# Graph neural network stack with edge aggregation and per-relation mean layers

A Trainium2 kernel in raw Bass, and a series of changes to it. Each change is traced through the code, then its result is given.

Each engine has its own instruction block, and explicit semaphores order every hand-over between engines. In the relational layer GpSimd gathers 128 edge rows per round by indirect DMA, VectorE builds one-hot rows from `code_r`, and TensorE multiplies the two in `scatter` into three rotating PSUM pairs, from which VectorE accumulates window sums of 64 nodes by 8 relations into `sums`. Between those rounds, `between(t)` on TensorE and VectorE uses banks 6 and 7 to bound weight norms and derive the scales and weight splits. TensorE's `turn_rows` transposes the scaled sums, ScalarE writes a high part and VectorE the low remainder into `rowT`, and three products of the parts give the hidden rows. A second scatter over `table2` is folded to nodes by matmuls with `place`.

## The inputs

The reference program's inputs, by name, type and shape:

~~~text
x: float32 [3125, 128]
src: int32 [100000]
dst: int32 [100000]
edge_type_8: int32 [100000]
L0_gnn_W1: float32 [128, 128]
L0_gnn_b1: float32 [128]
L0_gnn_g1: float32 [128]
L0_gnn_beta1: float32 [128]
L0_gnn_W2: float32 [128, 128]
L0_gnn_b2: float32 [128]
L0_gnn_g2: float32 [128]
L0_gnn_beta2: float32 [128]
L0_gnn_W3: float32 [128, 128]
L0_gnn_b3: float32 [128]
L0_gnn_g3: float32 [128]
L0_gnn_beta3: float32 [128]
L1_gnn_W: float32 [128, 128]
L1_gnn_b: float32 [128]
L2_gnn_eps: float32 [1]
L2_gnn_W1: float32 [128, 128]
L2_gnn_b1: float32 [128]
L2_gnn_g1: float32 [128]
L2_gnn_beta1: float32 [128]
L2_gnn_W2: float32 [128, 128]
L2_gnn_b2: float32 [128]
L2_gnn_g2: float32 [128]
L2_gnn_beta2: float32 [128]
L3_gnn_W1: float32 [8, 128, 256]
L3_gnn_root1: float32 [128, 256]
L3_gnn_b1: float32 [256]
L3_gnn_W2: float32 [8, 256, 128]
L3_gnn_root2: float32 [256, 128]
L3_gnn_b2: float32 [128]
~~~

## The kernel

This version passes the check below. Parts that the changes do not touch are left out, as marked.

~~~python
from contextlib import ExitStack
import concourse.bass as bass
from concourse import mybir
ALU = mybir.AluOpType
ACT = mybir.ActivationFunctionType
AX = mybir.AxisListType
F32 = mybir.dt.float32
F16 = mybir.dt.float16
I32 = mybir.dt.int32
U32 = mybir.dt.uint32
P = 128
EPS = 1e-5
REL = 8
WA, WA_LOG2, GA = 8, 3, 2
WR, WR_LOG2 = 64, 6
REGS = 32
ACT_SHARE = (4, 9)
AHEAD = 4
FX = 1024.0
class Mark:
    def __init__(self, sem):
        self.sem, self.n = sem, 0
    def up(self, by=1):
        self.n += by
        return self.n
# ... lines 26 to 43 left out
def gnn_stack(nc, io, out):
    N, D = io["x"].shape
    E = io["src"].shape[0]
    NB = -(-N // P)
    NP = NB * P
    FULL = N // P
    TAILN = N - FULL * P
    T = -(-E // P)
    TB = -(-T // P)
    TFULL = (E // P) // P
    TROWS = E // P - TFULL * P
    TREST = E - (E // P) * P
    TLAST = T - TFULL * P
    JA = T + -(-N // WA) - 1
    JR = T + -(-N // WR) - 1
    H = io["L3_gnn_W1"].shape[2]
    HB = H // P
    CH = 512
    NCH = -(-NP // CH)
    chunk = [(c * CH, min(CH, NP - c * CH)) for c in range(NCH)]
    quads = [range(b, min(b + 4, NB)) for b in range(0, NB, 4)]
    NQ = len(quads)
    G = WR * REL // P
    GN = P // REL
    NW4 = NB * P // WR
    WPB = P // WR
    RR = REL + 1
    GB = WPB * G
    ctx = ExitStack()
    with ctx:
        def sem(name):
            return ctx.enter_context(nc.semaphore(name))
        def sb(name, shape, dt, where=None):
            return (where or ctx).enter_context(nc.sbuf_tensor(name, shape, dt))
        pair = [ctx.enter_context(nc.psum_tensor(f"banks{i}", [P, 2 * CH], F32)) for i in range(4)]
# ... lines 79 to 95 left out
        scr_w = nc.dram_tensor("scr_windows", [1, JR], I32, kind="Internal").ap()
        scr_i = nc.dram_tensor("scr_index", [P, 2, JR], I32, kind="Internal").ap()
        scr_c = nc.dram_tensor("scr_code", [P, JR], F32, kind="Internal").ap()
        table1 = nc.dram_tensor("table1", [NP, 2 * D], F16, kind="Internal").ap()
        table2 = nc.dram_tensor("table2", [NP * REL, 2 * D], F16, kind="Internal").ap()
        ROW_NAMES = ["L0_gnn_b1", "L0_gnn_g1", "L0_gnn_beta1", "L0_gnn_b2", "L0_gnn_g2", "L0_gnn_beta2",
                     "L0_gnn_b3", "L0_gnn_g3", "L0_gnn_beta3", "L1_gnn_b", "L3_gnn_b2"]
        ROW = {name: rows[:, k, :] for k, name in enumerate(ROW_NAMES)}
        COL_NAMES = ["L2_gnn_b1", "L2_gnn_g1", "L2_gnn_beta1", "L2_gnn_b2", "L2_gnn_g2", "L2_gnn_beta2"]
        COL = {name: colp[:, k:k + 1] for k, name in enumerate(COL_NAMES)}
# ... lines 106 to 138 left out
        S_LO, S_HI, TYPE, D_LO, D_HI, TILE = 0, 1, 2, (3, 5), (4, 6), 7
        piece = carve([P, 8, TB, P // 2], F16)
        NPICK = 5
# ... lines 142 to 149 left out
        LG = 2 * GA
        NLO, NHI, NST = 4, 8, 2
        AHEAD_LO, AHEAD_HI = 2, 6
        NC = NB * WA * GA
        NG_LO = JA // LG
# ... lines 155 to 169 left out
        W_NAMES = ["L0_gnn_W1", "L0_gnn_W2", "L0_gnn_W3", "L1_gnn_W", "L2_gnn_W1", "L2_gnn_W2"]
        WT = {name: weights[:, k, :] for k, name in enumerate(W_NAMES)}
# ... lines 172 to 174 left out
        NG = 6
        NPAIR = 3
# ... lines 177 to 207 left out
        PRODUCTS = ((1, 0), (0, 1), (0, 0))
# ... lines 209 to 216 left out
        PARAMS = 16 * (len(ROW_NAMES) + len(COL_NAMES) + HB + 1)
# ... lines 218 to 246 left out
        PICKS = [(1, a0, min(CH, JR - a0)) for a0 in range(0, JR, CH)]
        NREL = len(PICKS)
        PICKS += [(0, a0, min(CH, JA - a0)) for a0 in range(0, JA, CH)]
        SUMS_OF = ({0: [S_LO], 1: [S_HI], 2: [D_LO[0], D_HI[0]], 3: [TILE]},
                   {0: [S_LO, S_HI], 1: [TYPE], 2: [D_LO[1], D_HI[1]], 3: [TILE]})
        def by_act(g):
            return g * ACT_SHARE[0] % ACT_SHARE[1] < ACT_SHARE[0]
# ... lines 254 to 257 left out
        TURNS = [turn_table(NB, 0), turn_table(NB, 18)]
        AGG = {"L0_1": 0, "L0_2": 1, "L0_3": 2, "L1": 3, "L2": 4}
        EVEN = -(-NCH // 2)
        ODD = NCH // 2
        def flip(v, n):
            return v[:, 0:n * P].rearrange("p (n q) -> p n q", q=P)
        def bcast(row, n):
            return row.unsqueeze(1).broadcast_to([P, n, D])
        def percol(col):
            return col.unsqueeze(2).broadcast_to([P, col.shape[1], D])
        SQUARES = []
# ... lines 269 to 274 left out
        NB_ODD, NB_EVEN = NB // 2, NB - NB // 2
        NORM_ACT_LAST = 2 * NB_ODD + 3 * NB_ODD
        NORM_DVE_LAST = 2 * NB_EVEN + NB + 3 * NB_EVEN
        block = ctx.enter_context(nc.Block())
        @block.sync
        def _(e):
# ... lines 281 to 305 left out
            e.dma_start(win[:, :], scr_w).then_inc(list_in, 16)
            e.dma_start(w1_r[:, 0:REL, :], io["L3_gnn_W1"].rearrange("r k o -> k r o")).then_inc(l3_in, 16)
            e.dma_start(w1_r[:, REL, :], io["L3_gnn_root1"]).then_inc(l3_in, 16)
            for h in range(HB):
                e.dma_start(w2_r[:, h, 0:REL, :],
                            io["L3_gnn_W2"][:, h * P:h * P + P, :].rearrange("r k o -> k r o")).then_inc(l3_in, 16)
            e.dma_start(w2_r[:, :, REL, :], io["L3_gnn_root2"].rearrange("(h k) o -> k h o", k=P)).then_inc(l3_in, 16)
            for i, quad in enumerate(quads):
                q0, q1 = quad[0], quad[-1] + 1
# ... lines 315 to 339 left out
        def _(e):
# ... lines 341 to 371 left out
                def count(b):
                    last = [p for p in pieces if p["i"] == b][-1]["row_done"]
                    e.wait_ge(back_act[t], last["act"])
                    if last["dve"]:
                        e.wait_ge(back_dve[t], last["dve"])
                    for h in range(NB):
                        m = e.matmul(bank[7][:, b:b + 1], adj[:, h, b * P:b * P + P], ones16[:, :],
                                     start=(h == 0), stop=(h == NB - 1))
                    if b == NB - 1:
                        m.then_inc(counted[t], 1)
# ... lines 382 to 415 left out
            def project(a, W):
                for i, quad in enumerate(quads):
                    if i % 2:
                        e.wait_ge(z_dve, ODD * a + i // 2 + 1)
                    else:
                        e.wait_ge(z_act, EVEN * a + i // 2 + 1)
                    for b in quad:
                        m = e.matmul(bank[i][:, b % 4 * P:b % 4 * P + P], zT[:, b * P:b * P + P], W, start=True, stop=True)
                    m.then_inc(projected, 1)
# ... lines 425 to 439 left out
            e.wait_ge(degree_read[1], 1)
            e.transpose(bank[7][:, 0:P], WT["L1_gnn_W"], ident[:, :]).then_inc(w_turned, 1)
            e.wait_ge(w_set, 1)
            project(3, weights[:, 6, :])
# ... lines 444 to 446 left out
            for layer in (1, 2):
                W = WT[f"L2_gnn_W{layer}"]
                for c, (c0, n) in enumerate(chunk):
                    if layer == 2:
                        if c % 4 == 0:
                            e.wait_ge(mlp_relu, c // 4 + 1)
                    elif c % 2:
                        e.wait_ge(z_dve, ODD * 4 + c // 2 + 1)
                    else:
# ... lines 456 to 459 left out
            for b in range(NB):
                m = e.transpose(bank[b // 4 % 7][:, b % 4 * P:b % 4 * P + P], cur[:, b * P:b * P + P], ident[:, :])
                if b % 4 == 3 or b == NB - 1:
                    m.then_inc(mlp_turned, 1)
            def scatter(which):
                base = which * JR
                for j in range(JR):
                    s = j % NG
                    uses = which * (-(-(JR - s) // NG)) + j // NG + 1
                    e.wait_ge(gathered[s], 16 * uses)
                    e.wait_ge(hot_set, base + j + 1)
                    if j >= NPAIR:
                        e.wait_ge(accumulated, base + j - NPAIR + 1)
                    ps = pair[j % NPAIR]
                    for g in range(G):
                        for q, (a, b) in enumerate([(D, 2 * D + 1), (0, D)]):
                            m = e.matmul(ps[:, g * CH // 2:g * CH // 2 + b - a], hot[:, s, g * P:g * P + P],
                                         gath[:, s, a:b], start=(q == 0), stop=(q == 1), skip_group_check=True)
                    m.then_inc(scattered, 1)
                    if which == 0 and j >= REGS:
                        between(j - REGS)
            starts = [0, RR, 14, 16, 24]
            bits = {starts[i] + p: (i, p) for i, (_, _, pieces) in enumerate(SQUARES) for p in range(len(pieces))}
            def between(t):
                if t in bits:
                    i, p = bits[t]
                    _, to, pieces = SQUARES[i]
                    if t == 0:
                        e.wait_ge(squared, 4)
                        e.wait_ge(ones_set, 1)
                    if p == 0 and i >= 2:
                        e.wait_ge(bound_set, {2: 2, 3: 1, 4: 3}[i])
                    v = pieces[p]
                    e.matmul(to[:, 0:v.shape[1]], ones_all[:, :], v, start=(p == 0), stop=(p == len(pieces) - 1),
                             skip_group_check=True).then_inc(square_sum, 1)
            def turn_rows(nb):
                g0 = nb * GB
                for h in range(2):
                    e.wait_ge(row_scaled, nb + 1)
                    if nb:
                        e.wait_ge(row_low, 2 * (nb - 1) + h + 1)
                    for q in range(4):
                        m = e.transpose(bank[h][:, q * P:q * P + P], sums_g[:, g0 + 4 * h + q, 0:D], ident[:, :])
                    m.then_inc(row_turned, 1)
                if nb:
                    e.wait_ge(x_low, nb)
                e.transpose(bank[2][:, 0:P], xres[:, nb, :], ident[:, :]).then_inc(x_turned, 1)
            def hidden(nb):
                s = nb % 2
# ... lines 509 to 512 left out
                for o in range(HB):
                    for i, (wq, zq) in enumerate(PRODUCTS):
                        for r in range(RR):
                            m = e.matmul(bank[3][:, o * P:o * P + P], w1p[:, wq, r, o * P:o * P + P], rowT[:, s, zq, r, :],
                                         start=(i == 0 and r == 0), stop=(i == 2 and r == RR - 1), skip_group_check=True)
                m.then_inc(hid_sum, 1)
            def table_rows(nb):
                s = nb % 2
                e.wait_ge(hid_low, nb + 1)
                for y in range(2):
                    if nb:
                        e.wait_ge(tab_low, 2 * (nb - 1) + y + 1)
                    for i, (hq, wq) in enumerate(PRODUCTS):
                        for k in range(HB):
                            m = e.matmul(bank[4 + y][:, :], hTp[:, s, hq, k, :],
                                         w2p[:, wq, k, 4 * y:4 * y + 4, :].rearrange("p r d -> p (r d)"),
                                         start=(i == 0 and k == 0), stop=(i == 2 and k == HB - 1))
                    m.then_inc(tab_sum, 1)
                if nb:
                    e.wait_ge(root_read, nb)
                for i, (hq, wq) in enumerate(PRODUCTS):
                    for k in range(HB):
                        m = e.matmul(bank[6][:, 0:P], hTp[:, s, hq, k, :], w2p[:, wq, k, REL, :], start=(i == 0 and k == 0),
                                     stop=(i == 2 and k == HB - 1))
                m.then_inc(root_sum, 1)
# ... lines 538 to 541 left out
            hidden(0)
            for nb in range(NB):
                if nb + 1 < NB:
                    hidden(nb + 1)
                if nb + 2 < NB:
                    turn_rows(nb + 2)
                table_rows(nb)
            e.wait_ge(tab_low, 2 * NB)
            scatter(1)
            e.wait_ge(place_set, 1)
            for nb in range(NB):
                g0, c = nb * GB, nb % 4
                e.wait_ge(row_scaled, NB + nb + 1)
                if nb >= 4:
                    e.wait_ge(place_read, nb - 3)
                for q in range(GB):
                    m = e.matmul(bank[2 * c][:, 0:D], place[:, q, :], sums_g[:, g0 + q, 0:D], start=(q == 0),
                                 stop=(q == GB - 1))
                m.then_inc(placed, 1)
        @block.gpsimd
        def _(e):
            e.memset(ident[:, :], 0.0).then_inc(const_set, 1)
            e.wait_ge(const_set, 1)
            e.affine_select(out=ident[:, :], in_=ident[:, :], compare_op=ALU.not_equal, fill=1.0, base=0,
                            pattern=[[-1, P]], channel_multiplier=1).then_inc(const_set, 1)
            e.wait_ge(const_set, 2)
            e.tensor_copy(ident16[:, :], ident[:, :]).then_inc(const_set, 1)
            e.memset(ones_row[:, :], 1.0).then_inc(const_set, 1)
            e.memset(ones16[:, :], 1.0).then_inc(const_set, 1)
            e.iota(steps[:, :], pattern=[[1, JA]], base=0, channel_multiplier=0,
                   allow_small_or_imprecise_dtypes=True).then_inc(const_set, 1)
            e.iota(tcol[:, :], pattern=[[P, TB]], base=0, channel_multiplier=1,
                   allow_small_or_imprecise_dtypes=True).then_inc(const_set, 1)
            e.memset(flat[:, plan_end:free_end], 0.0).then_inc(rest_zero, 1)
            e.wait_ge(planned, 1)
            e.wait_ge(plan_out, 48 * NREL)
            e.memset(flat[:, cut:plan_end], 0.0).then_inc(plan_zero, 1)
            e.iota(iota[:, :], pattern=[[1, NC]], base=0, channel_multiplier=0,
                   allow_small_or_imprecise_dtypes=True).then_inc(iotas_set, 1)
            e.iota(minus_iota[:, :], pattern=[[-1, P]], base=0, channel_multiplier=0,
                   allow_small_or_imprecise_dtypes=True).then_inc(iotas_set, 1)
            e.wait_ge(iotas_set, 2)
# ... lines 584 to 587 left out
                    j = g * LG + k
                    e.tensor_scalar(lo_hot[:, g % NLO, k, :], minus_iota[:, :], nlo[:, j:j + 1], None,
                                    ALU.is_equal).then_inc(low_pool, 1)
            e.wait_ge(x_top, 1)
            e.partition_all_reduce(small[:, 7:8], small[:, 6:7], P, bass.bass_isa.ReduceOp.max).then_inc(x_max, 1)
            e.wait_ge(summed, NCH * 5)
            e.memset(gath[:, :, :], 1.0).then_inc(rel_set, 1)
            e.iota(iota_r[:, :], pattern=[[1, G * P]], base=0, channel_multiplier=0,
                   allow_small_or_imprecise_dtypes=True).then_inc(rel_set, 1)
            e.memset(place[:, :, :], 1.0).then_inc(own_pool, 1)
            e.wait_ge(own_pool, 1)
            e.affine_select(out=place[:, :, :], in_=place[:, :, :], compare_op=ALU.is_ge, fill=0.0, base=0,
                            pattern=[[REL * GN, P // GN], [-REL, P]], channel_multiplier=1).then_inc(own_pool, 1)
            e.wait_ge(own_pool, 2)
            e.affine_select(out=place[:, :, :], in_=place[:, :, :], compare_op=ALU.is_ge, fill=0.0, base=REL - 1,
                            pattern=[[-REL * GN, P // GN], [REL, P]], channel_multiplier=-1).then_inc(place_set, 1)
            e.memset(ones_all[:, :], 1.0).then_inc(ones_set, 1)
            e.memset(sums[:, :, :, :], 0.0).then_inc(sums_zero, 1)
            def gather(which, table):
                base = which * JR
                for j in range(JR):
                    s = j % NG
                    if base + j >= NG:
                        e.wait_ge(scattered, base + j - NG + 1 if j >= NG else base)
                    e.indirect_dma_start(
                        gath[:, s, 0:2 * D], None, table,
                        bass.IndirectOffsetOnAxis(ap=index[:, which, j:j + 1].bitcast(U32), axis=0)).then_inc(gathered[s], 16)
# ... lines 615 to 625 left out
        def _(e):
            for k, name in enumerate(ROW_NAMES):
                e.dma_start(rows[:, k, :],
                            io[name].rearrange("(a d) -> a d", a=1).broadcast_to([P, D])).then_inc(param_in, 16)
            for k, name in enumerate(COL_NAMES):
                e.dma_start(colp[:, k:k + 1], io[name].rearrange("(d a) -> d a", a=1)).then_inc(param_in, 16)
# ... lines 632 to 634 left out
            e.dma_start(colp[:, 10:11],
                        io["L2_gnn_eps"].rearrange("(a d) -> a d", a=1).broadcast_to([P, 1])).then_inc(param_in, 16)
            dst2 = io["dst"][0:(E // P) * P].rearrange("(t e) -> t e", e=P)[:, P - 1:P]
            e.wait_ge(cleared, 4)
# ... lines 639 to 651 left out
            def distances(g, k):
                i = turn_of[g]
                if k == 0 and i >= 2:
                    e.wait_ge(low_act, i - 1)
                j = g * LG + k
                e.activation(dist[:, i % 2, k * P:(k + 1) * P], iota[:, 0:P], ACT.Abs, bias=nlo[:, j:j + 1],
                             scale=1.0).then_inc(low_dist, 1)
            def low_hots(g):
                if g >= NLO:
                    e.wait_ge(crossed, (g - NLO + 1) * LG)
                e.wait_ge(low_dist, LG * (turn_of[g] + 1))
                e.activation(lo_hot[:, g % NLO, :, :].rearrange("p k i -> p (k i)"), dist[:, turn_of[g] % 2, :], ACT.Relu,
                             bias=1.0, scale=-1.0).then_inc(low_act, 1)
# ... lines 665 to 700 left out
            def sqrt(n):
                e.wait_ge(var_set, roots.n + 1)
                e.activation(root[:, 1, 0:n], root[:, 0, 0:n], ACT.Sqrt).then_inc(root_set, 1)
                roots.up()
            def split_high(src, quad, scale):
                q0, q1 = quad[0], quad[-1] + 1
                e.activation(split[:, q0:q1, 0, :], src[:, q0:q1, :],
                             ACT.Copy if isinstance(scale, float) else ACT.Identity, scale=scale).then_inc(split_hi, 1)
                splits.up()
            def z_rows(a, unscale_):
                func = ACT.Copy if isinstance(unscale_, float) else ACT.Identity
                for c in range(0, NCH, 2):
                    c0, n = chunk[c]
                    e.wait_ge(summed, NCH * a + c + 1)
                    e.activation(zT[:, c0:c0 + n], bank[c][:, 0:n], func, scale=unscale_).then_inc(z_act, 1)
            def normalize(dst, src, quad):
                for b in quad:
                    if b % 2:
                        e.activation(dst[:, b, :], src[:, b, :], ACT.Identity, bias=nmr[:, b:b + 1],
                                     scale=rstd[:, b:b + 1]).then_inc(norm_act, 1)
                        normals.up()
# ... lines 722 to 735 left out
            def next_stream(which):
                sqrt(NB)
                e.wait_ge(normed, 4 + which)
                dves = 2 * NB_EVEN + NB + which * NB_EVEN
                for quad in quads:
                    normalize(xres, znode, quad)
                    dves += sum(b % 2 == 0 for b in quad)
                    e.wait_ge(norm_dve, dves)
                    e.wait_ge(norm_act, normals.n)
                    split_high(xres, quad, FX)
# ... lines 746 to 781 left out
            e.activation(sqb, colp[:, 8:8 + HB], ACT.Square).then_inc(squared, 1)
            e.activation(sqr.rearrange("p (h d) -> p h d", d=D), w2_r[:, :, REL, :], ACT.Square).then_inc(squared, 1)
            e.activation(sq2.rearrange("p (h c) -> p h c", h=HB), w2_r[:, :, 0:REL, :].rearrange("p h r d -> p h (r d)"),
                         ACT.Square).then_inc(squared, 1)
            e.wait_ge(bound_set, 6)
            e.activation(bound[:, 12:16], bound[:, 8:12], ACT.Sqrt).then_inc(bound_root, 1)
            e.wait_ge(scale_set, 1)
            e.activation(w1p[:, 0, :, :].rearrange("p r o -> p (r o)"), w1[:, :], ACT.Identity,
                         scale=scales[:, 0, 0:1]).then_inc(w_high, 1)
            e.wait_ge(w_low, RR)
            e.activation(w2p[:, 0, :, :, :], w2_r[:, :, :, :], ACT.Identity, scale=scales[:, 0, 2:3]).then_inc(w_high, 1)
            e.wait_ge(w_low, RR + HB * RR)
            def turn_rows(nb):
                s = nb % 2
                for h in range(2):
                    v = bank[h][:, :].rearrange("p (n r) -> p n r", r=REL)
                    hi = rowT[:, s, 0, 0:REL, h * 4 * GN:(h + 1) * 4 * GN].rearrange("p r n -> p n r")
                    e.wait_ge(row_turned, 2 * nb + h + 1)
                    if h == 0 and nb >= 2:
                        e.wait_ge(hid_sum, nb - 1)
                    e.activation(hi, v, ACT.Copy).then_inc(row_high, 1)
                e.wait_ge(x_turned, nb + 1)
                e.activation(rowT[:, s, 0, REL, :], bank[2][:, 0:P], ACT.Copy, scale=FX).then_inc(x_high, 1)
            def hidden(nb):
                s = nb % 2
                e.wait_ge(hid_sum, nb + 1)
# ... lines 808 to 816 left out
            def table_rows(nb):
                s = nb % 2
                for y in range(2):
                    rows2 = parts[:, s, 8 * y:8 * y + 8, :].rearrange("p (r q) d -> p r q d", q=2)
                    e.wait_ge(tab_sum, 2 * nb + y + 1)
                    if nb >= 2 and y == 0:
                        e.wait_ge(table2_out[s], 16 * (nb // 2))
                    e.activation(rows2[:, :, 0, :], bank[4 + y].rearrange("p (r d) -> p r d", d=D), ACT.Identity,
                                 scale=unscale[:, 2:3]).then_inc(tab_high, 1)
# ... lines 826 to 839 left out
        def _(e):
# ... lines 841 to 851 left out
            for i in range(3):
                e.wait_ge(tab_in[i], 48)
            tile3 = tcol[:, :].unsqueeze(2).broadcast_to([P, TB, P])
            e.tensor_copy(piece[:, TYPE, :, :], tab_i[:, 2, :, :]).then_inc(own_dve, 1)
            own.up()
            e.tensor_copy(piece[:, TILE, :, :], tile3).then_inc(own_dve, 1)
            own.up()
            def low_high(v, lo, hi):
                e.wait_ge(own_dve, own.n)
                e.tensor_scalar(v_i[:, 1, :, :], v, P - 1, None, ALU.bitwise_and).then_inc(own_dve, 1)
                a = own.up()
                e.wait_ge(own_dve, a)
                e.tensor_copy(piece[:, lo, :, :], v_i[:, 1, :, :]).then_inc(own_dve, 1)
                own.up()
                e.tensor_tensor(piece[:, hi, :, :], v, v_i[:, 1, :, :], ALU.subtract).then_inc(own_dve, 1)
                own.up()
            low_high(tab_i[:, 0, :, :], S_LO, S_HI)
            for k, lg, W in ((0, WA_LOG2, WA), (1, WR_LOG2, WR)):
                e.wait_ge(own_dve, own.n)
                e.tensor_scalar(tmp_i[:, :], tab_i[:, 1, :, P - 1], lg, None, ALU.logical_shift_right).then_inc(own_dve, 1)
# ... lines 872 to 878 left out
                e.wait_ge(own_dve, own.up())
                e.scalar_tensor_tensor(out=v_i[:, 0, :, :], in0=tile3, scalar=float(W), in1=tab_i[:, 1, :, :],
                                       op0=ALU.mult, op1=ALU.add).then_inc(own_dve, 1)
                own.up()
# ... lines 883 to 894 left out
            def expand(c):
                k, a0, n = PICKS[c]
                W = (WA, WR)[k]
                banks = bank[4 * (c % 2):4 * (c % 2) + 4]
                st = steps[:, a0:a0 + n]
                PLACE, GE, IN, WIN, X, Y = (exp_f[:, i, 0:n] for i in range(6))
                e.wait_ge(picked, TB * (c + 1))
                e.wait_ge(own_dve, own.n)
                e.scalar_tensor_tensor(out=PLACE, in0=st, scalar=-float(W), in1=banks[2][:, 0:n], op0=ALU.mult,
                                       op1=ALU.add).then_inc(own_dve, 1)
                at_place = own.up()
                e.scalar_tensor_tensor(out=WIN, in0=banks[3][:, 0:n], scalar=-1.0, in1=st, op0=ALU.mult,
                                       op1=ALU.add).then_inc(own_dve, 1)
                at_win = own.up()
                e.wait_ge(own_dve, at_place)
                e.tensor_scalar(GE, PLACE, 0.0, None, ALU.is_ge).then_inc(own_dve, 1)
                e.wait_ge(own_dve, own.up())
                e.scalar_tensor_tensor(out=IN, in0=PLACE, scalar=float(W), in1=GE, op0=ALU.is_lt,
                                       op1=ALU.mult).then_inc(own_dve, 1)
                at_in = own.up()
                if k == 0:
                    e.tensor_scalar(nlo[:, a0:a0 + n], banks[0][:, 0:n], -1.0, None, ALU.mult).then_inc(own_dve, 1)
                    own.up()
                    e.wait_ge(own_dve, at_in)
                    e.scalar_tensor_tensor(out=X, in0=banks[1][:, 0:n], scalar=float(WA * GA) / P, in1=PLACE, op0=ALU.mult,
                                           op1=ALU.add).then_inc(sums_read, 1)
                    two = WIN.rearrange("p (a b) -> p a b", b=GA)
                    e.wait_ge(own_dve, at_win)
                    e.tensor_tensor(Y.rearrange("p (a b) -> p a b", b=GA), two,
                                    two[:, :, 0:1].broadcast_to([P, n // GA, GA]), ALU.subtract).then_inc(own_dve, 1)
                    e.wait_ge(own_dve, own.up())
                    e.wait_ge(sums_read, c + 1)
                    e.scalar_tensor_tensor(out=X, in0=Y, scalar=float(WA), in1=X, op0=ALU.mult, op1=ALU.add).then_inc(own_dve, 1)
                    e.wait_ge(own_dve, own.up())
                    e.scalar_tensor_tensor(out=Y, in0=X, scalar=1.0, in1=IN, op0=ALU.add, op1=ALU.mult).then_inc(own_dve, 1)
                    e.wait_ge(own_dve, own.up())
                    e.tensor_scalar(code[:, a0:a0 + n], Y, -1.0, None, ALU.add).then_inc(own_dve, 1)
                    own.up()
                    w = e.tensor_scalar(wcol[:, a0 // GA:(a0 + n) // GA], WIN[0:1, 0:n:GA], float(WA), None, ALU.mult)
                    if c == len(PICKS) - 1:
                        w.then_inc(planned, 1)
                    else:
                        w.then_inc(own_dve, 1)
                        own.up()
                else:
                    if c:
                        e.wait_ge(plan_out, 48 * c)
                    e.tensor_copy(out_i[:, 0, 0:n], banks[0][:, 0:n]).then_inc(own_dve, 1)
                    own.up()
                    e.tensor_copy(Y, banks[1][:, 0:n]).then_inc(own_dve, 1)
                    at_y = own.up()
                    e.wait_ge(own_dve, at_in)
                    e.scalar_tensor_tensor(out=X, in0=PLACE, scalar=float(REL), in1=banks[1][:, 0:n], op0=ALU.mult,
                                           op1=ALU.add).then_inc(own_dve, 1)
                    at_x = own.up()
                    e.wait_ge(own_dve, at_y)
                    e.scalar_tensor_tensor(out=out_i[:, 1, 0:n], in0=banks[0][:, 0:n], scalar=float(REL), in1=Y,
                                           op0=ALU.mult, op1=ALU.add).then_inc(sums_read, 1)
                    e.wait_ge(own_dve, at_x)
                    e.scalar_tensor_tensor(out=GE, in0=X, scalar=1.0, in1=IN, op0=ALU.add, op1=ALU.mult).then_inc(own_dve, 1)
                    e.wait_ge(own_dve, own.up())
                    e.tensor_scalar(out_c[:, 0:n], GE, -1.0, None, ALU.add).then_inc(own_dve, 1)
# ... lines 957 to 973 left out
            def high_hot(j):
                if j < JA:
                    if j >= NHI:
                        e.wait_ge(crossed, j - NHI + 1)
                    e.tensor_scalar(hi_hot[:, j % NHI, :], iota[:, :], code[:, j:j + 1], None,
                                    ALU.is_equal).then_inc(high, 1)
# ... lines 980 to 1021 left out
            def take_degrees(t):
                e.wait_ge(counted[t], 1)
                e.tensor_copy(deg[:, :], bank[7][:, 0:NB]).then_inc(degree_read[t], 1)
                e.wait_ge(degree_read[t], 1)
# ... lines 1026 to 1040 left out
            def stats_of(src, quad, at):
                for b in quad:
                    e.wait_ge(own_dve, at[b])
                    e.bn_stats(stats[:, b, :], src[:, b, :]).then_inc(own_dve, 1)
                    own.up()
                e.wait_ge(own_dve, own.n)
                for b in quad:
                    e.bn_aggr(mv[:, b, :], stats[:, b, :]).then_inc(own_dve, 1)
                    own.up()
            def norm_params():
                e.wait_ge(own_dve, own.n)
                rsqrt(rstd[:, :], mv[:, :, 1], EPS)
                e.scalar_tensor_tensor(out=nmr[:, :], in0=mv[:, :, 0], scalar=-1.0, in1=rstd[:, :], op0=ALU.mult,
                                       op1=ALU.mult).then_inc(normed, 1)
                e.wait_ge(normed, norms.up())
            def normalize(dst, src, quad, both=True):
                for b in quad:
                    if b % 2 and both:
                        normal_acts.up()
                    else:
                        e.tensor_scalar(dst[:, b, :], src[:, b, :], rstd[:, b:b + 1], nmr[:, b:b + 1], ALU.mult,
                                        ALU.add).then_inc(norm_dve, 1)
                        normals.up()
            def split_low(src, quad, scale):
                q0, q1 = quad[0], quad[-1] + 1
                e.wait_ge(split_hi, highs.up())
                e.scalar_tensor_tensor(out=split[:, q0:q1, 1, :], in0=src[:, q0:q1, :], scalar=scale,
                                       in1=split[:, q0:q1, 0, :], op0=ALU.mult, op1=ALU.subtract).then_inc(split_lo, 1)
                lows.up()
            def z_rows(a, unscale_):
                for c in range(1, NCH, 2):
                    c0, n = chunk[c]
                    e.wait_ge(summed, NCH * a + c + 1)
                    e.tensor_scalar(zT[:, c0:c0 + n], bank[c][:, 0:n], unscale_, None, ALU.mult).then_inc(z_dve, 1)
# ... lines 1075 to 1146 left out
            def next_stream():
                norm_params()
                for quad in quads:
                    normalize(xres, znode, quad)
                    e.wait_ge(norm_act, normal_acts.n)
                    e.wait_ge(norm_dve, normals.n)
                    split_low(xres, quad, FX)
# ... lines 1154 to 1159 left out
            for i, quad in enumerate(quads):
# ... lines 1161 to 1169 left out
                stats_of(znode, quad, at)
            e.tensor_scalar(weights[:, 6, :], ident[:, :], colp[:, 10:11], FX, ALU.mult, ALU.mult).then_inc(eps_set, 1)
            next_stream()
            z_rows(4, 1.0 / FX)
# ... lines 1174 to 1206 left out
            def one_hot(which, j):
                s, base = j % NG, which * JR
                if base + j >= NG:
                    e.wait_ge(scattered, base + j - NG + 1 if j >= NG else base)
                e.tensor_scalar(hot[:, s, :], iota_r[:, :], code_r[:, j:j + 1], None, ALU.is_equal).then_inc(hot_set, 1)
            def relation_sums(which, factor):
                base = which * JR
                for j in range(AHEAD):
                    one_hot(which, j)
                for j in range(JR):
                    ps = pair[j % NPAIR]
                    if j % REGS == 0:
                        n = min(REGS, JR - j)
                        e.load(regs[0:n], win[0:1, j:j + n])
                    e.wait_ge(scattered, base + j + 1)
                    if j:
                        e.wait_ge(accumulated, base + j)
                    c = e.snap(regs[j % REGS], min_val=0, max_val=NW4 - 1)
                    a = sums[:, bass.ds(c, 1), :, :].rearrange("p o g d -> p (o g) d")
# ... lines 1226 to 1231 left out
                cnt = sums[:, :, :, D].rearrange("p w g -> p (w g)")
                e.wait_ge(accumulated, base + JR)
                e.tensor_scalar(inv[:, :], cnt, 1.0, None, ALU.max).then_inc(own_dve, 1)
                e.wait_ge(own_dve, own.up())
# ... lines 1236 to 1239 left out
            SUMMED = {}
# ... lines 1241 to 1244 left out
            def between(t):
                if t == 10:
                    e.wait_ge(square_sum, SUMMED["W1"])
                    e.tensor_reduce(bound[:, 8:9], bank[6][:, 0:H], AX.X, ALU.add).then_inc(bound_set, 1)
                elif t == 12:
                    e.wait_ge(square_sum, SUMMED["B1"])
                    e.tensor_reduce(bound[:, 1:2], bank[7][:, 0:HB], AX.X, ALU.add).then_inc(bound_set, 1)
                elif t == 13:
                    e.wait_ge(bound_set, 2)
                    e.scalar_tensor_tensor(out=bound[:, 2:3], in0=bound[:, 8:9], scalar=float(RR * D), in1=bound[:, 1:2],
                                           op0=ALU.mult, op1=ALU.add).then_inc(own_dve, 1)
                    own.up()
                elif t in (18, 20):
                    q = (t - 18) // 2
                    e.wait_ge(square_sum, SUMMED[f"w2{q}"])
                    e.tensor_reduce(bound[:, 3 + q:4 + q], bank[7 - q][:, :], AX.X, ALU.max).then_inc(own_dve, 1)
                    own.up()
                elif t in (19, 21):
                    q = (t - 19) // 2
                    e.tensor_reduce(bound[:, 5 + q:6 + q], bank[7 - q][:, :], AX.X, ALU.add).then_inc(bound_set, 1)
                elif t == 26:
                    e.wait_ge(square_sum, SUMMED["R2"])
                    e.tensor_reduce(bound[:, 7:8], bank[7][:, 0:HB * D], AX.X, ALU.add).then_inc(bound_set, 1)
                elif t == 27:
                    e.wait_ge(bound_set, 5)
                    e.tensor_reduce(bound[:, 10:11], bound[:, 5:8], AX.X, ALU.add).then_inc(own_dve, 1)
                    own.up()
                elif t == 28:
                    e.wait_ge(own_dve, own.n)
                    e.tensor_reduce(bound[:, 0:1], bound[:, 3:5], AX.X, ALU.max).then_inc(own_dve, 1)
                    own.up()
                elif t == 29:
                    e.wait_ge(own_dve, own.n)
                    e.tensor_scalar(bound[:, 9:10], bound[:, 2:3], 2.0, None, ALU.mult).then_inc(own_dve, 1)
                    own.up()
                elif t == 30:
                    e.wait_ge(own_dve, own.n)
                    e.tensor_tensor(bound[:, 11:12], bound[:, 9:10], bound[:, 0:1], ALU.mult).then_inc(bound_set, 1)
                elif t == 32:
                    e.wait_ge(bound_root, 1)
                    e.tensor_scalar(bound[:, 12:16], bound[:, 12:16], 2.0 ** -50, 2.0 ** 60, ALU.max,
                                    ALU.min).then_inc(own_dve, 1)
                    own.up()
                elif t == 33:
                    e.wait_ge(own_dve, own.n)
                    e.tensor_scalar(boundi[:, :], bound[:, 12:16].bitcast(I32), 0x7F800000, None,
                                    ALU.bitwise_and).then_inc(own_dve, 1)
                    own.up()
                elif t == 34:
                    e.wait_ge(own_dve, own.n)
                    e.tensor_scalar(scales[:, 1, :], boundi[:, :].bitcast(F32), 2.0 ** -14, None,
                                    ALU.mult).then_inc(own_dve, 1)
                    own.up()
                elif t == 35:
                    e.wait_ge(own_dve, own.n)
                    e.reciprocal(scales[:, 0, :], scales[:, 1, :]).then_inc(scale_set, 1)
                elif t == 36:
                    e.wait_ge(scale_set, 1)
                    e.scalar_tensor_tensor(out=unscale[:, 0:1], in0=scales[:, 0, 1:2], scalar=1.0 / FX,
                                           in1=scales[:, 1, 0:1], op0=ALU.mult, op1=ALU.mult).then_inc(own_dve, 1)
                    own.up()
                elif t == 37:
                    e.tensor_tensor(unscale[:, 1:2], scales[:, 1, 1:2], scales[:, 1, 2:3], ALU.mult).then_inc(own_dve, 1)
                    own.up()
                elif t == 38:
                    e.wait_ge(own_dve, own.n)
                    e.tensor_tensor(unscale[:, 2:3], unscale[:, 1:2], scales[:, 0, 3:4], ALU.mult).then_inc(own_dve, 1)
                    own.up()
                elif t == 39:
                    e.tensor_scalar(unscale[:, 4:4 + HB], colp[:, 8:8 + HB], scales[:, 0, 1:2], None,
                                    ALU.mult).then_inc(own_dve, 1)
                    own.up()
                elif 41 <= t < 41 + RR:
                    r = t - 41
                    if r == 0:
                        e.wait_ge(w_high, 1)
                    e.scalar_tensor_tensor(out=w1p[:, 1, r, :], in0=w1_r[:, r, :], scalar=scales[:, 0, 0:1],
                                           in1=w1p[:, 0, r, :], op0=ALU.mult, op1=ALU.subtract).then_inc(w_low, 1)
                elif 42 + RR <= t < 42 + RR + HB * RR:
                    h, r = divmod(t - 42 - RR, RR)
                    if h == 0 and r == 0:
# ... lines 1326 to 1328 left out
            def scale_rows(nb):
                g0 = nb * GB
                e.tensor_tensor(sums_g[:, g0:g0 + GB, 0:D], sums_g[:, g0:g0 + GB, 0:D],
                                inv[:, g0:g0 + GB].unsqueeze(2).broadcast_to([P, GB, D]), ALU.mult).then_inc(row_scaled, 1)
            e.wait_ge(sums_zero, 1)
            e.wait_ge(list_in, 48)
            e.wait_ge(rel_set, 2)
            relation_sums(0, 1.0)
            def turn_rows(nb):
                s = nb % 2
                for h in range(2):
                    v = bank[h][:, :].rearrange("p (n r) -> p n r", r=REL)
                    hi, lo = (rowT[:, s, q, 0:REL, h * 4 * GN:(h + 1) * 4 * GN].rearrange("p r n -> p n r") for q in range(2))
                    e.wait_ge(row_high, 2 * nb + h + 1)
                    e.tensor_tensor(lo, v, hi, ALU.subtract).then_inc(row_low, 1)
                e.wait_ge(x_high, nb + 1)
                e.scalar_tensor_tensor(out=rowT[:, s, 1, REL, :], in0=bank[2][:, 0:P], scalar=FX, in1=rowT[:, s, 0, REL, :],
                                       op0=ALU.mult, op1=ALU.subtract).then_inc(x_low, 1)
            def hidden(nb):
                s = nb % 2
                e.wait_ge(hid_high, nb + 1)
                e.tensor_tensor(hTp[:, s, 1, :, :], h32[:, :, :], hTp[:, s, 0, :, :], ALU.subtract).then_inc(hid_low, 1)
            def table_rows(nb):
                s = nb % 2
                for y in range(2):
                    rows2 = parts[:, s, 8 * y:8 * y + 8, :].rearrange("p (r q) d -> p r q d", q=2)
                    e.wait_ge(tab_high, 2 * nb + y + 1)
                    e.scalar_tensor_tensor(out=rows2[:, :, 1, :], in0=bank[4 + y].rearrange("p (r d) -> p r d", d=D),
                                           scalar=unscale[:, 2:3], in1=rows2[:, :, 0, :], op0=ALU.mult,
                                           op1=ALU.subtract).then_inc(tab_low, 1)
                e.wait_ge(root_sum, nb + 1)
                e.scalar_tensor_tensor(out=root_out[:, nb, :], in0=bank[6][:, 0:P], scalar=unscale[:, 1:2],
                                       in1=ROW["L3_gnn_b2"], op0=ALU.mult, op1=ALU.add).then_inc(root_read, 1)
# ... lines 1362 to 1395 left out
_INS = ['x', 'src', 'dst', 'edge_type_8'] + [f"L0_gnn_{p}{i}" for i in (1, 2, 3) for p in ("W", "b", "g", "beta")] + \
# ... lines 1397 to 1399 left out
def kernel(**inputs):
# ... lines 1401 to 1406 left out
    for name in _INS:
        a = _np.ascontiguousarray(inputs[name])
        arrays[f"in_{name}_dram"] = a
        io[name] = nc.dram_tensor(f"in_{name}_dram", a.shape, _mybir.dt.from_np(a.dtype), kind="ExternalInput").ap()
    x = arrays["in_x_dram"]
    out = nc.dram_tensor("out_0_dram", x.shape, _mybir.dt.from_np(x.dtype), kind="ExternalOutput").ap()
# ... lines 1413 to 1416 left out
~~~

## The check

Each version is built for the chip and then run in the instruction-level simulator with its race detector on. The run must end, and the outputs must be finite and agree with the reference within bounds. A version can fail by a data race (a PSUM bank conflict among them), a semaphore race, a deadlock, NaN or inf, wrong values, a read of memory that it has not written, or a refusal by the build. The simulator fills memory that was never written with NaN and refuses most reads of bytes that still belong to an earlier tile.

## Change 1, to the kernel above

~~~diff
--- before.py
+++ after.py
@@ -488,7 +488,7 @@
                         e.wait_ge(squared, 4)
                         e.wait_ge(ones_set, 1)
                     if p == 0 and i >= 2:
-                        e.wait_ge(bound_set, {2: 2, 3: 1, 4: 3}[i])
+                        e.wait_ge(bound_set, {2: 2, 3: 1, 4: 4}[i])
                     v = pieces[p]
                     e.matmul(to[:, 0:v.shape[1]], ones_all[:, :], v, start=(p == 0), stop=(p == len(pieces) - 1),
                              skip_group_check=True).then_inc(square_sum, 1)
@@ -1254,8 +1254,8 @@
                     e.scalar_tensor_tensor(out=bound[:, 2:3], in0=bound[:, 8:9], scalar=float(RR * D), in1=bound[:, 1:2],
                                            op0=ALU.mult, op1=ALU.add).then_inc(own_dve, 1)
                     own.up()
-                elif t in (18, 20):
-                    q = (t - 18) // 2
+                elif t in (15, 17):
+                    q = (t - 15) // 2
                     e.wait_ge(square_sum, SUMMED[f"w2{q}"])
                     e.tensor_reduce(bound[:, 3 + q:4 + q], bank[7 - q][:, :], AX.X, ALU.max).then_inc(own_dve, 1)
                     own.up()
~~~

The change moves VectorE's two max reductions of `bank[7 - q]` from turns 18 and 20 to 15 and 17, and raises TensorE's wait before the last entry of `SQUARES` to `bound_set` 4. Two things are to be checked: whether `square_sum` can reach `SUMMED[f"w2{q}"]` at the new turns, and whether `bound_set` reaches 4 without needing the matmul that waits for it.

TensorE's `starts = [0, RR, 14, 16, 24]` puts entry 2 of `SQUARES` at turn 14 and entry 3 at 16. `HB` is 2, so `sq2` has 2 × 1024 columns: four pieces of 512, two per bank, at turns 14–15 and 16–17. Those are `scatter` rounds 47 and 49 at the end. Round j waits for `accumulated` through round j − 3, so they need sums through rounds 44 and 46, turns 12 and 14. One-hots run `AHEAD` = 4 rounds in front. Entry 2 needs `bound_set` 2, raised at turn 12, and entry 3 needs 1, raised at turn 10. VectorE's waits at 15 and 17 therefore look only at work that does not need them.

`bound_set` rises at turns 10, 12, 19 and 21, reaching 4 at turn 21. Up to there VectorE waits on `W1`, `B1`, `w20` and `w21`, never on `R2`, which is entry 4 at turn 24. There is no circle, and the add over `bank[7]` at turn 19 has finished before entry 4 overwrites it. Turn 28 still waits `own_dve` for both maxima.

Verdict: it passes the check.

Result: the version passed the check.

## Change 2, to the kernel above

~~~diff
--- before.py
+++ after.py
@@ -1273,19 +1273,19 @@
                     e.wait_ge(own_dve, own.n)
                     e.tensor_reduce(bound[:, 0:1], bound[:, 3:5], AX.X, ALU.max).then_inc(own_dve, 1)
                     own.up()
-                elif t == 29:
+                elif t == 23:
                     e.wait_ge(own_dve, own.n)
                     e.tensor_scalar(bound[:, 9:10], bound[:, 2:3], 2.0, None, ALU.mult).then_inc(own_dve, 1)
                     own.up()
-                elif t == 30:
+                elif t == 24:
                     e.wait_ge(own_dve, own.n)
                     e.tensor_tensor(bound[:, 11:12], bound[:, 9:10], bound[:, 0:1], ALU.mult).then_inc(bound_set, 1)
-                elif t == 32:
+                elif t == 26:
                     e.wait_ge(bound_root, 1)
                     e.tensor_scalar(bound[:, 12:16], bound[:, 12:16], 2.0 ** -50, 2.0 ** 60, ALU.max,
                                     ALU.min).then_inc(own_dve, 1)
                     own.up()
-                elif t == 33:
+                elif t == 27:
                     e.wait_ge(own_dve, own.n)
                     e.tensor_scalar(boundi[:, :], bound[:, 12:16].bitcast(I32), 0x7F800000, None,
                                     ALU.bitwise_and).then_inc(own_dve, 1)
~~~

The change relabels four steps of VectorE's `between(t)`, from the doubling into `bound[:, 9:10]` to the mask into `boundi`, from turns 29, 30, 32 and 33 to 23, 24, 26 and 27. Two things are to be checked: whether `bound[:, 0:1]` is written before the product into `bound[:, 11:12]` reads it, and whether the `elif` chain reaches the clamp and the mask at turns 26 and 27.

`bound[:, 0:1]` is written at turn 28, by `e.tensor_reduce(bound[:, 0:1], bound[:, 3:5], AX.X, ALU.max)`. The product `e.tensor_tensor(bound[:, 11:12], bound[:, 9:10], bound[:, 0:1], ALU.mult)` now stands at turn 24, where no earlier branch matches, so it is built. The doubling at turn 23 is sound, because `bound[:, 2:3]` comes from turn 13. The product's `e.wait_ge(own_dve, own.n)` counts only instructions already issued, and the maximum is four turns away. The product thus reads a column of `bound` that has not been written.

Turns 26 and 27 already belong to `elif t == 26:`, the sum for `R2`, and `elif t == 27:`, the sum into `bound[:, 10:11]`. Both stand higher in the chain, so the clamp and the mask are never built, and turn 34 would read `boundi` without its mask step. The early product also makes `bound_set` reach 6 at turn 26, letting ScalarE's square root start before turn 27 has written `bound[:, 10:11]`. These faults come after turn 24, so the product's read is met first.

Verdict: it reads memory that it has not written, or goes out of bounds.

Result: the version read memory that it had not written, or went out of bounds.

~~~text
RuntimeError: Attempt to read data for sbuf tensor bound (id: 35) accessed memory that's potentially conflicting with
  - split (line 77, 
~~~

## Change 3, to the kernel above

~~~diff
--- before.py
+++ after.py
@@ -548,7 +548,7 @@
                 table_rows(nb)
             e.wait_ge(tab_low, 2 * NB)
             scatter(1)
-            e.wait_ge(place_set, 1)
+            e.wait_ge(place_set, WPB * P // WR)
             for nb in range(NB):
                 g0, c = nb * GB, nb % 4
                 e.wait_ge(row_scaled, NB + nb + 1)
@@ -594,13 +594,13 @@
             e.memset(gath[:, :, :], 1.0).then_inc(rel_set, 1)
             e.iota(iota_r[:, :], pattern=[[1, G * P]], base=0, channel_multiplier=0,
                    allow_small_or_imprecise_dtypes=True).then_inc(rel_set, 1)
-            e.memset(place[:, :, :], 1.0).then_inc(own_pool, 1)
+            e.memset(place[:, :, :], 0.0).then_inc(own_pool, 1)
             e.wait_ge(own_pool, 1)
-            e.affine_select(out=place[:, :, :], in_=place[:, :, :], compare_op=ALU.is_ge, fill=0.0, base=0,
-                            pattern=[[REL * GN, P // GN], [-REL, P]], channel_multiplier=1).then_inc(own_pool, 1)
-            e.wait_ge(own_pool, 2)
-            e.affine_select(out=place[:, :, :], in_=place[:, :, :], compare_op=ALU.is_ge, fill=0.0, base=REL - 1,
-                            pattern=[[-REL * GN, P // GN], [REL, P]], channel_multiplier=-1).then_inc(place_set, 1)
+            for a in range(0, P, WR):
+                for w in range(WPB):
+                    e.tensor_copy(place[a:a + WR, w * G:(w + 1) * G, w * WR:(w + 1) * WR],
+                                  ident[a:a + WR, a:a + WR].unsqueeze(1).broadcast_to([WR, G, WR])).then_inc(place_set, 1)
+                    e.wait_ge(place_set, a // WR * WPB + w + 1)
             e.memset(ones_all[:, :], 1.0).then_inc(ones_set, 1)
             e.memset(sums[:, :, :, :], 0.0).then_inc(sums_zero, 1)
             def gather(which, table):
@@ -944,7 +944,7 @@
                     e.tensor_copy(Y, banks[1][:, 0:n]).then_inc(own_dve, 1)
                     at_y = own.up()
                     e.wait_ge(own_dve, at_in)
-                    e.scalar_tensor_tensor(out=X, in0=PLACE, scalar=float(REL), in1=banks[1][:, 0:n], op0=ALU.mult,
+                    e.scalar_tensor_tensor(out=X, in0=banks[1][:, 0:n], scalar=float(WR), in1=PLACE, op0=ALU.mult,
                                            op1=ALU.add).then_inc(own_dve, 1)
                     at_x = own.up()
                     e.wait_ge(own_dve, at_y)
@@ -1337,8 +1337,8 @@
             def turn_rows(nb):
                 s = nb % 2
                 for h in range(2):
-                    v = bank[h][:, :].rearrange("p (n r) -> p n r", r=REL)
-                    hi, lo = (rowT[:, s, q, 0:REL, h * 4 * GN:(h + 1) * 4 * GN].rearrange("p r n -> p n r") for q in range(2))
+                    v = bank[h][:, :].rearrange("p (r n) -> p r n", n=WR)
+                    hi, lo = (rowT[:, s, q, 0:REL, h * WR:(h + 1) * WR] for q in range(2))
                     e.wait_ge(row_high, 2 * nb + h + 1)
                     e.tensor_tensor(lo, v, hi, ALU.subtract).then_inc(row_low, 1)
                 e.wait_ge(x_high, nb + 1)
~~~

The change orders a window's sums by relation, then node, in the code built by `expand`, rebuilds `place` from copies of `ident`, and rewrites the views in VectorE's `turn_rows`. Two things are to be checked: whether `place` maps each row of `sums_g` to the node that the code assigns it, and whether ScalarE's and VectorE's `turn_rows` put each column of `bank[h]` at the same place in `rowT`.

In `expand`, `banks[1]` is the type r and `PLACE` the node n in its window, so the code is 64r + n. Row p of group g holds code 128g + p, whose node is p % 64. The copies, with a in {0, 64} and w in {0, 1}, put a 64-wide identity into groups 4w to 4w + 3 and columns from 64w, so row p of group q feeds node 64(q // 4) + p % 64. That matches. GpSimd waits for `place_set` 1, 2, 3, 4 in turn, and TensorE waits for `WPB * P // WR` = 4.

TensorE's transposes make column 64r + n of `bank[h]`. ScalarE writes hi(r, n) from column 8n + r, while VectorE, after `row_high`, writes lo(r, n) as column 64r + n minus hi(r, n). The engines differ, yet hi + lo is column 64r + n, up to the rounding of lo, whatever hi holds. `PRODUCTS` multiplies the high weight by both parts. Only `(1, 0)` meets hi alone, and `w1p[:, 1, r, :]` is just the rounding remainder of the weight. The error stays at rounding size.

Verdict: it passes the check.

Result: the version passed the check.

## Change 4, to the kernel above

~~~diff
--- before.py
+++ after.py
@@ -1337,8 +1337,8 @@
             def turn_rows(nb):
                 s = nb % 2
                 for h in range(2):
-                    v = bank[h][:, :].rearrange("p (n r) -> p n r", r=REL)
-                    hi, lo = (rowT[:, s, q, 0:REL, h * 4 * GN:(h + 1) * 4 * GN].rearrange("p r n -> p n r") for q in range(2))
+                    v = bank[h][:, :].rearrange("p (r n) -> p r n", n=WR)
+                    hi, lo = (rowT[:, s, q, 0:REL, h * WR:(h + 1) * WR] for q in range(2))
                     e.wait_ge(row_high, 2 * nb + h + 1)
                     e.tensor_tensor(lo, v, hi, ALU.subtract).then_inc(row_low, 1)
                 e.wait_ge(x_high, nb + 1)
~~~

The change makes VectorE's `turn_rows` view `bank[h]` as relation, then node, and address `hi` and `lo` in `rowT` without the rearrangement. Two things are to be checked: whether the new view agrees with the column order that the code from `expand` gives `bank[h]`, and whether each element of `hi` that VectorE subtracts was written by ScalarE's `turn_rows` from the same element of `bank[h]`.

`expand` computes X with `in0=PLACE, scalar=float(REL), in1=banks[1][:, 0:n]`, so a code is 8n + r for node n and type r. Row p of group g in a window holds code 128g + p, and TensorE's `turn_rows` transposes group 4h + q to columns from 128q of `bank[h]`. Column 8n + r therefore belongs to node n, relation r. The new view `"p (r n) -> p r n"` takes column 64r + n for that pair. The two agree only where n = 9r, which is 8 of 512 columns.

ScalarE keeps `"p (n r) -> p n r"` and writes hi(r, n) from column 8n + r, the right element. VectorE waits for `row_high`, then writes lo(r, n) as column 64r + n minus that hi. For r = 0, n = 1 it takes column 1, which is node 0's relation 1, minus column 8. In `hidden`, `PRODUCTS` adds the high weight times `lo` and times `hi`, so hi + lo counts, and that sum is column 64r + n. Nearly every relation mean reaches the wrong node or relation, and the hidden rows and the output are wrong.

Verdict: it gives wrong values.

Result: the version gave wrong values.

~~~text
output 0 (3125, 128): relative error 2.904e-01 (under 2e-2 is asked for); farthest at (2243, 63): 0.22001510858535767 for 1.7183640003204346
~~~

## Change 5, on top of change 3

~~~diff
--- before.py
+++ after.py
@@ -548,7 +548,7 @@
                 table_rows(nb)
             e.wait_ge(tab_low, 2 * NB)
             scatter(1)
-            e.wait_ge(place_set, WPB * P // WR)
+            e.wait_ge(place_set, 1)
             for nb in range(NB):
                 g0, c = nb * GB, nb % 4
                 e.wait_ge(row_scaled, NB + nb + 1)
@@ -794,8 +794,8 @@
             def turn_rows(nb):
                 s = nb % 2
                 for h in range(2):
-                    v = bank[h][:, :].rearrange("p (n r) -> p n r", r=REL)
-                    hi = rowT[:, s, 0, 0:REL, h * 4 * GN:(h + 1) * 4 * GN].rearrange("p r n -> p n r")
+                    v = bank[h][:, :].rearrange("p (r n) -> p r n", n=WR)
+                    hi = rowT[:, s, 0, 0:REL, h * WR:(h + 1) * WR]
                     e.wait_ge(row_turned, 2 * nb + h + 1)
                     if h == 0 and nb >= 2:
                         e.wait_ge(hid_sum, nb - 1)
~~~

The change lowers TensorE's wait on `place_set` to 1, and gives ScalarE's `turn_rows` relation-major views of `bank[h]` and `rowT`. Two things are to be checked: whether every copy into `place` is ordered before the matmuls that read it, by this wait or by another chain of semaphores, and whether `hi` in ScalarE's `turn_rows` matches the column order of `bank[h]` and VectorE's `lo`.

Each of the four copies raises `place_set` by one, and TensorE's own wait of 1 covers only the first. GpSimd itself waits after every copy: `a // WR * WPB + w + 1` gives 1, 2, 3, 4. Only past 4 does it issue the memset of `sums` that raises `sums_zero`. VectorE executes `e.wait_ge(sums_zero, 1)` before `relation_sums(0, 1.0)`, whose `one_hot` calls raise `hot_set`. TensorE's `scatter(0)` waits for `hot_set` at its first round, long before the loop over `place[:, q, :]`. Every copy has thus landed before any matmul reads `place`. The same GpSimd waits keep the copies and the following memset of `ones_all` apart.

The version it starts from makes a code 64r + n in `expand`, and TensorE's transposes carry it to column 64r + n of `bank[h]`. ScalarE's `"p (r n) -> p r n"` with n=WR now sends that column to `rowT` at relation r, node 64h + n. VectorE, after `row_high`, subtracts the `hi` at the same (r, n) from the same column. High and low parts come from one element, in the order that `hidden` expects.

Verdict: it passes the check.

Result: the version passed the check.
